# A change to a kernel

A Trainium2 kernel in raw Bass. Each change is traced through the code before it is run; then its result is given, and at the end why.

## The inputs

From the reference program:

~~~python
kernel_name = 'mk_adj_resnorm_d1_adj_r2_9b4b28'
_drawn_inputs = setup_inputs
def setup_inputs(seed: int=0):
    np.random.seed(seed)
    _w = jnp.asarray
    def _rec_inputs():
        import jax
        import jax.numpy as jnp
        _gk = jax.random.key(seed)
        x = -0.0005207 + 1.001 * jax.random.normal(jax.random.fold_in(_gk, 1), (4096, 128), jnp.float32)
        _a = jax.random.bernoulli(jax.random.fold_in(_gk, 2), 0.000976562, (4096, 4096))
        _a = jnp.logical_or(_a, jnp.eye(4096, dtype=bool))
        _af = _a.astype(jnp.float32)
        _af = _af * jax.random.uniform(jax.random.fold_in(_gk, 3), (4096, 4096), jnp.float32, 0.05, 1)
        adj = _af
        return (x, adj)
    x, adj = _rec_inputs()
    def _L0_gnn_setup():
        import jax, jax.numpy as jnp
        import numpy as np
        N, IN_DIM, HID = (4096, 128, 128)
        def _gcn_layer(x, adj, W, b):
            d_inv_sqrt = (jnp.sum(adj, axis=1) + 1e-09) ** (-0.5)
            msg = d_inv_sqrt[:, None] * adj * d_inv_sqrt[None, :] @ x
            return jax.nn.relu(msg @ W + b)
        key = jax.random.key(seed)
        ks = jax.random.split(key, 9)
        feature_x = jax.random.normal(ks[0], (N, IN_DIM), dtype=jnp.float32)
        spatial_x = jax.random.normal(ks[1], (N, IN_DIM), dtype=jnp.float32)
        adj = jax.random.uniform(ks[2], (N, N), dtype=jnp.float32)
        s_in = 1.0 / np.sqrt(IN_DIM)
        s_hid = 1.0 / np.sqrt(2 * HID)
        W_f = jax.random.uniform(ks[3], (IN_DIM, HID), dtype=jnp.float32, minval=-s_in, maxval=s_in)
        b_f = jax.random.uniform(ks[4], (HID,), dtype=jnp.float32, minval=-s_in, maxval=s_in)
        W_s = jax.random.uniform(ks[5], (IN_DIM, HID), dtype=jnp.float32, minval=-s_in, maxval=s_in)
        b_s = jax.random.uniform(ks[6], (HID,), dtype=jnp.float32, minval=-s_in, maxval=s_in)
        W_att = jax.random.uniform(ks[7], (2 * HID, 1), dtype=jnp.float32, minval=-s_hid, maxval=s_hid)
        b_att = jax.random.uniform(ks[8], (1,), dtype=jnp.float32, minval=-s_hid, maxval=s_hid)
        return {'feature_x': feature_x, 'spatial_x': spatial_x, 'adj': adj, 'W_f': W_f, 'b_f': b_f, 'W_s': W_s, 'b_s': b_s, 'W_att': W_att, 'b_att': b_att}
    _L0_gnn_all = _L0_gnn_setup()
    _L0_gnn_in = {k: v for k, v in _L0_gnn_all.items() if k in ('spatial_x', 'W_f', 'b_f', 'W_s', 'b_s', 'W_att', 'b_att')}
    del _L0_gnn_all
    return {'x': x, 'adj': adj, 'L0_gnn_spatial_x': _L0_gnn_in['spatial_x'], 'L0_gnn_W_f': _L0_gnn_in['W_f'], 'L0_gnn_b_f': _L0_gnn_in['b_f'], 'L0_gnn_W_s': _L0_gnn_in['W_s'], 'L0_gnn_b_s': _L0_gnn_in['b_s'], 'L0_gnn_W_att': _L0_gnn_in['W_att'], 'L0_gnn_b_att': _L0_gnn_in['b_att']}
def setup_inputs(seed=0):
    import zlib
    import numpy as np
    out = dict(_drawn_inputs(seed))
    spreads = {}
    factors = {'L0_gnn_b_f': 3.271, 'L0_gnn_b_s': 2.998, 'L0_gnn_W_att': 5.685}
    for name, (base, spread) in spreads.items():
        noise = np.random.default_rng([zlib.crc32(name.encode()), seed]).standard_normal(out[name].shape)
        drawn = base * np.exp(spread * noise) if base else spread * noise
        out[name] = jnp.asarray(drawn.astype(out[name].dtype))
    for name, factor in factors.items():
        out[name] = (out[name] * factor).astype(out[name].dtype)
    return out
~~~

## The kernel

This version passes the check below. Lines that stand in the diff are not repeated here, as marked.

~~~python
from contextlib import ExitStack
import concourse.bass as bass
from concourse import mybir
ALU = mybir.AluOpType
ACT = mybir.ActivationFunctionType
AX = mybir.AxisListType
F32 = mybir.dt.float32
F32R = mybir.dt.float32r
P = 128
IB = 512
GT = 4
RAWS = 3
# ... lines 13 to 25 stand in the diff
    H = W_f.shape[1]
    H2 = 2 * H
# ... lines 28 to 60 stand in the diff
    watt_v = W_att.rearrange("h a -> a h").to_broadcast([P, H2])
    batt_v = b_att.rearrange("(a h) -> a h", a=1).to_broadcast([P, 1])
    with ExitStack() as ctx:
        def sb(name, shape, dt=F32):
            return ctx.enter_context(nc.sbuf_tensor(name, shape, dt))
        def ps(name, shape, dt=F32):
            return ctx.enter_context(nc.psum_tensor(name, shape, dt))
        def sem(name):
            return ctx.enter_context(nc.semaphore(name))
        raw = sb("raw", [P, RAWS, BLK])
        nat = sb("nat", [P, NATS, N // 2])
        Ah = sb("Ah", [P, SPLITS, BLK], F32R)
        Al = sb("Al", [P, SPLITS, BLK], F32R)
        acc = sb("acc", [P, G, 2, IB])
        Yh = sb("Yh", [P, YRING, H2], F32R)
# ... lines 76 to 81 stand in the diff
        epsc = sb("epsc", [P, 1])
        Wfs = sb("Wfs", [P, H2])
# ... lines 84 to 103 stand in the diff
        Yl_ok = sem("Yl_ok")
        high_ok = sem("high_ok")
        low_ok = sem("low_ok")
        early_done = sem("early_done")
        half_done = sem("half_done")
        evac_ok = sem("evac_ok")
        w_ok = sem("w_ok")
        z_ok = sem("z_ok")
        relu_ok = sem("relu_ok")
        dif_ok = sem("dif_ok")
# ... lines 114 to 207 stand in the diff
                mm = pe.matmul(to, Yh[:, t % YRING, hs], low, start=False, stop=last)
# ... lines 209 to 250 stand in the diff
                if k >= SPLITS:
                    item_done(dve, k - SPLITS)
                for a, b in pieces(k):
                    raw_here(dve, k, a)
                    dve.wait_ge(high_ok, GT * k + b)
# ... lines 256 to 261 stand in the diff
                if r >= YRING:
                    item_done(dve, 8 * (r // GT - 1) - 1)
                dve.scalar_tensor_tensor(out=Yl[:, r % YRING, :], in0=xs[:, r, :], scalar=D[:, r:r + 1],
# ... lines 265 to 329 stand in the diff
                if k >= SPLITS:
                    item_done(act, k - SPLITS)
                for a, b in pieces(k):
# ... lines 333 to 422 stand in the diff
    from concourse.bass_utils import run_bass_kernel_spmd
# ... lines 424 to 435 stand in the diff
    args.append(nc.dram_tensor("out", inputs["x"].shape, F32, kind="ExternalOutput").ap())
    build(nc, *args)
    return run_bass_kernel_spmd(nc, [arrays], core_ids=[0]).results[0]["out"]
~~~

## The check

Each version is built for the chip and then run in the instruction-level simulator with its race detector on. The run must end, and the outputs must be finite and agree with the reference within bounds. A version can fail by a data race, a semaphore race, a deadlock, NaN or inf, wrong values, a read of memory that it has not written, or a refusal by the build. The simulator fills memory that was never written with NaN and refuses most reads of bytes that still belong to an earlier tile.

## Change 1, to the kernel above

~~~diff
--- before.py
+++ after.py
@@ -13,13 +13,36 @@
 SPLITS = 3
 NATS = 3
 YRING = 8
-ROWS = 6
+ROWS = 10
 def plan(T):
     G = T // GT
-    items = [[(g, t) for g in range(4)] for t in range(GT)]
-    items += [[(g, t) for t in range(GT)] for g in range(4, G)]
-    items += [[(g, s * GT + t) for t in range(GT)] for s in range(1, G) for g in range(G)]
-    return items
+    runs, items = [], []
+    def spread(gs, tiles):
+        new = [len(runs) + i for i in range(len(gs))]
+        runs.extend((g, tiles, i) for i, g in enumerate(gs))
+        items.extend([(e, t) for e in new] for t in tiles)
+    def column(gs, tiles):
+        new = [len(runs) + i for i in range(len(gs))]
+        runs.extend((g, tiles, i % 4) for i, g in enumerate(gs))
+        blocks = [(e, t) for e in new for t in tiles]
+        items.extend(blocks[i:i + 4] for i in range(0, len(blocks), 4))
+    low_gs, high_gs = list(range(4)), list(range(4, G))
+    for tiles in ([0, 1], [2, 3]):
+        spread(low_gs, tiles)
+        column(high_gs, tiles)
+    for s in range(1, G - 2):
+        tiles = list(range(s * GT, (s + 1) * GT))
+        if s <= 2:
+            spread(low_gs, tiles)
+            column(high_gs, tiles)
+        else:
+            column(low_gs + high_gs, tiles)
+    first = len(runs)
+    s6, s7 = list(range((G - 2) * GT, (G - 1) * GT)), list(range((G - 1) * GT, T))
+    runs.extend((g, s6 + s7, g % 3) for g in range(G))
+    order = [(0, s6), (1, s6), (0, s7), (1, s7)] + [(g, s) for g in range(2, G) for s in (s6, s7)]
+    items.extend([(first + g, t) for t in s] for g, s in order)
+    return runs, items
 def build(nc, At, adj, xs_in, W_f, W_s, b_f, b_s, W_att, b_att, out):
     N = adj.shape[0]
     F = W_f.shape[0]
@@ -28,33 +51,71 @@
     T = N // P
     G = T // GT
     assert F == P and H == P and T % GT == 0 and G == 8
-    items = plan(T)
+    runs, items = plan(T)
     K = len(items)
+    FINAL = K - 2 * G
+    FIRST_LAST = len(runs) - G
     BLK = GT * IB
-    def sum_of(k):
-        return 3 if k < 4 else k
-    def item_of(e):
-        return 3 if e < 4 else e
-    FINAL = K - G
-    def pair(e):
-        return e % 4 if e < FINAL else (e - FINAL) % 3
-    def before_in_pair(e):
-        return max((d for d in range(max(0, e - 4), e) if pair(d) == pair(e)), default=None)
-    def halves_at(k):
-        if k < 7:
-            return [(k + 1, 0), (k + 1, 1)]
-        n = 16 + (k - 7)
-        return [(n // 2, n % 2)] if n < 2 * T else []
-    def y_before(k):
-        rows = [r for r in range(1, T) if (r - 1 if r < 8 else 9 + 2 * (r - 8)) == k - 1]
-        return ([0] if k == 0 else []) + rows
-    NL = T
+    assert K == T * G // GT
+    def sweeps(k):
+        order, i = [], 0
+        while i < GT:
+            n = i
+            while n < GT and items[k][n][0] == items[k][i][0]:
+                n += 1
+            order += [(j, half) for half in range(2) for j in range(i, n)]
+            i = n
+        return order
+    done_no, last_signal, end_item = {}, {}, {}
+    for k in range(K):
+        for j, half in sweeps(k):
+            e, t = items[k][j]
+            if t == runs[e][1][-1]:
+                done_no[e, half] = len(done_no) + 1
+                last_signal[k] = ("half", len(done_no))
+                end_item[e] = k
+        j, half = sweeps(k)[-1]
+        e, t = items[k][j]
+        if t != runs[e][1][-1]:
+            last_signal[k] = ("early", 1 + sum(s == "early" for s, n in last_signal.values()))
+    evac_order = sorted(range(len(runs)), key=lambda e: done_no[e, 0])
+    evac_no = {e: i for i, e in enumerate(evac_order)}
+    ends = [end_item[FIRST_LAST + g] for g in range(G)]
+    def same_pair_before(e):
+        return max((evac_no[d] for d in range(e) if runs[d][2] == runs[e][2]), default=None)
+    def same_group_before(e):
+        return max((evac_no[d] for d in range(e) if runs[d][0] == runs[e][0]), default=None)
+    STEADY = 12
+    halves = {k: [] for k in range(K)}
+    for k, r in [(0, 0), (1, 1), (4, 2), (5, 3), (8, 4), (9, 5), (10, 6), (11, 7)]:
+        halves[k] = [(r, 0), (r, 1)]
+    n, k = 16, STEADY
+    while n < 2 * T:
+        for _ in range(2 if (k - STEADY) % 3 == 0 else 1):
+            if n < 2 * T:
+                halves[k].append((n // 2, n % 2))
+                n += 1
+        k += 1
+    def y_position(r):
+        whole = next(k for k in range(K) if (r, 1) in halves[k])
+        s = r // GT
+        if s < 2:
+            return whole
+        free = (s - 1) * G + 2 + (r % GT if s < G - 1 else 0)
+        return max(whole, free)
+    y_at = {k: [] for k in range(K)}
+    for r in range(T):
+        y_at[y_position(r)].append(r)
     H_F, H_S, H_ALL = slice(0, H), slice(H, H2), slice(0, H2)
-    Y_OUT, XS = slice(H2, H2 + F), slice(H2 + F, H2 + 2 * F)
-    L_GATE, L_Y, L_NORM = 1, 3, 5
+    Y_OUT = slice(H2, H2 + F)
+    L_MIX, L_JOIN, L_NORM = 4, 6, 7
+    TAIL = G - 1
+    def group_at(k, lag):
+        return next((g for g in range(G) if FINAL + (ends[g] - FINAL) + lag == k), None)
     At_v = At.rearrange("(k p c) -> k p c", p=P, c=BLK)
     adj_v = adj.rearrange("(r p) (h c) -> r h p c", p=P, h=2)
-    xs_v = xs_in.rearrange("(m t p) f -> m p t f", t=GT, p=P)
+    adj_q = adj.rearrange("(r p) (q c) -> r q p c", p=P, q=4)
+    xs_v = xs_in.rearrange("(m p t f) -> m p t f", p=P, t=GT, f=H2)
     out_v = out.rearrange("(r p) f -> r p f", p=P)
     bf_v = b_f.rearrange("(a h) -> a h", a=1).to_broadcast([P, H])
     bs_v = b_s.rearrange("(a h) -> a h", a=1).to_broadcast([P, H])
@@ -76,6 +137,7 @@
         Yl = sb("Yl", [P, YRING, H2], F32R)
         xs = sb("xs", [P, T, H2])
         rs = sb("rs", [P, T, 2])
+        rs0 = sb("rs0", [P, 6])
         dg = sb("dg", [P, T])
         D = sb("D", [P, T])
         mhalf = sb("mhalf", [P, 1])
@@ -84,20 +146,25 @@
         bias = sb("bias", [P, H2])
         watt = sb("watt", [P, H2])
         batt = sb("batt", [P, 1])
-        fin = sb("fin", [P, ROWS, 2 * H2])
+        fin = sb("fin", [P, ROWS, H2 + F])
         junk = sb("junk", [P, 2, H2])
+        dead = sb("dead", [P, H2])
         lg = sb("lg", [P, ROWS, 2])
         st6 = sb("st6", [P, 6])
-        mv = sb("mv", [P, ROWS, 4])
+        mv = sb("mv", [P, ROWS, 5])
         sums = ps("sums", [P, 4, 2, IB])
         raw_in = [sem(f"raw_in{i}") for i in range(RAWS)]
         raw0_in = [sem(f"raw0_in{i}") for i in range(GT)]
+        raw1_in = [sem(f"raw1_in{i}") for i in range(GT)]
         nat_in = [sem(f"nat_in{i}") for i in range(NATS)]
-        xs_sem = [sem(f"xs_in{i}") for i in range(2)]
+        nat0_in = [sem(f"nat0_in{i}") for i in range(4)]
+        x_first = sem("x_first")
+        xs_sem = [sem(f"xs_in{i}") for i in range(G)]
         const_in = sem("const_in")
         pool_const = sem("pool_const")
         rs_act = sem("rs_act")
         rs_dve = sem("rs_dve")
+        part_ok = sem("part_ok")
         dg_ok = sem("dg_ok")
         D_ok = sem("D_ok")
         Yh_ok = sem("Yh_ok")
@@ -114,94 +181,96 @@
         res_ok = sem("res_ok")
         hw_ok = sem("hw_ok")
         logit_ok = sem("logit_ok")
+        dlogit_ok = sem("dlogit_ok")
         gate_ok = sem("gate_ok")
         y_ok = sem("y_ok")
         stats_ok = sem("stats_ok")
         aggr_ok = sem("aggr_ok")
         vare_ok = sem("vare_ok")
         rstd_ok = sem("rstd_ok")
+        shift_ok = sem("shift_ok")
         norm_ok = sem("norm_ok")
         stored = sem("stored")
         block = ctx.enter_context(nc.Block())
         def item_done(eng, k):
-            if k < 3:
-                eng.wait_ge(early_done, k + 1)
-            else:
-                eng.wait_ge(half_done, 2 * (sum_of(k) + 1))
+            which, n = last_signal[k]
+            eng.wait_ge(half_done if which == "half" else early_done, n)
         def raw_here(eng, k, piece):
             if k == 0:
                 eng.wait_ge(raw0_in[piece], 16)
-            elif k % RAWS == 0:
-                eng.wait_ge(raw_in[0], 16 * (k // RAWS))
+            elif k == 1:
+                eng.wait_ge(raw1_in[piece], 16)
             else:
-                eng.wait_ge(raw_in[k % RAWS], 16 * (k // RAWS + 1))
+                slot = k % RAWS
+                before = 1 if slot < 2 else 0
+                eng.wait_ge(raw_in[slot], 16 * (k // RAWS + 1 - before))
         def pieces(k):
-            return [(i, i + 1) for i in range(GT)] if k == 0 else [(0, GT)]
+            return [(i, i + 1) for i in range(GT)] if k < 2 else [(0, GT)]
         def nat_here(eng, n):
-            eng.wait_ge(nat_in[n % NATS], 16 * (n // NATS + 1))
-        def nat_summed(eng, n):
-            if n == 1:
-                eng.wait_ge(rs_dve, 1)
+            slot = n % NATS
+            before = 1 if slot < 2 else 0
+            eng.wait_ge(nat_in[slot], 16 * (n // NATS + 1 - before))
+        def rows_summed(eng, n):
+            if n < 2:
+                eng.wait_ge(rs_act, 1 + n)
+                eng.wait_ge(rs_dve, 1 + n)
             else:
-                eng.wait_ge(rs_act, n if n > 1 else 1)
-        def rows_summed(eng, r):
-            eng.wait_ge(rs_act, 1 if r == 0 else 2 * r + 1)
-            if r == 0:
-                eng.wait_ge(rs_dve, 1)
-        rows_of = [(FINAL + u // GT, (items[FINAL + u // GT][0][0]) * GT + u % GT) for u in range(T)]
+                eng.wait_ge(rs_act, n + 1)
         @block.sync
         def _(sp):
             def load_item(k):
                 if k >= RAWS:
                     sp.wait_ge(low_ok, GT * (k - RAWS + 1))
-                if k == 0:
+                if k < 2:
                     for i in range(GT):
-                        sp.dma_start(raw[:, 0, i * IB:(i + 1) * IB],
-                                     At_v[0, :, i * IB:(i + 1) * IB]).then_inc(raw0_in[i], 16)
+                        sp.dma_start(raw[:, k, i * IB:(i + 1) * IB],
+                                     At_v[k, :, i * IB:(i + 1) * IB]).then_inc((raw0_in, raw1_in)[k][i], 16)
                 else:
                     sp.dma_start(raw[:, k % RAWS, :], At_v[k]).then_inc(raw_in[k % RAWS], 16)
             def load_half(r, h):
                 n = 2 * r + h
+                if r == 0:
+                    for q in (2 * h, 2 * h + 1):
+                        sp.dma_start(nat[:, h, (q % 2) * (N // 4):(q % 2 + 1) * (N // 4)],
+                                     adj_q[0, q]).then_inc(nat0_in[q], 16)
+                    return
                 if n >= NATS:
-                    nat_summed(sp, n - NATS)
+                    rows_summed(sp, n - NATS)
                 sp.dma_start(nat[:, n % NATS, :], adj_v[r, h]).then_inc(nat_in[n % NATS], 16)
             def load_x(m):
-                if m >= 2:
-                    sp.wait_ge(xs_sem[m % 2], 16 * (m // 2))
-                sp.dma_start(xs[:, m * GT:(m + 1) * GT, :], xs_v[m]).then_inc(xs_sem[m % 2], 16)
-            load_half(0, 0)
-            load_half(0, 1)
-            load_x(0)
+                sp.dma_start(xs[:, m * GT:(m + 1) * GT, :], xs_v[m]).then_inc(xs_sem[m], 16)
             for k in range(K):
+                for r, h in halves[k]:
+                    load_half(r, h)
+                if k == 0:
+                    sp.dma_start(xs[:, 0:1, :], xs_v[0, :, 0:1, :]).then_inc(x_first, 16)
+                if k == 1:
+                    sp.dma_start(xs[:, 1:GT, :], xs_v[0, :, 1:GT, :]).then_inc(xs_sem[0], 16)
                 load_item(k)
-                for r, h in halves_at(k):
-                    load_half(r, h)
-                if k == 2:
+                if k == 6:
                     load_x(1)
-                if k == 5:
+                if k % G == 3 and k > G and k // G + 1 < G:
+                    load_x(k // G + 1)
+                if k == 3 * G:
                     sp.dma_start(Wfs[:, 0:H], W_f).then_inc(const_in, 16)
                     sp.dma_start(Wfs[:, H:H2], W_s).then_inc(const_in, 16)
                     sp.dma_start(bias[:, 0:H], bf_v).then_inc(const_in, 16)
                     sp.dma_start(bias[:, H:H2], bs_v).then_inc(const_in, 16)
                     sp.dma_start(watt[:, :], watt_v).then_inc(const_in, 16)
                     sp.dma_start(batt[:, :], batt_v).then_inc(const_in, 16)
-                if k % G == 4 and k > G and k // G + 1 < G:
-                    load_x(k // G + 1)
-            for u in range(T):
-                r = rows_of[u][1]
-                sp.wait_ge(norm_ok, u + 1)
+            for r in range(T):
+                sp.wait_ge(norm_ok, r + 1)
                 sp.dma_start(out_v[r], xs[:, r, 0:F]).then_inc(stored, 16)
             sp.wait_ge(stored, 16 * T)
         @block.tensor
         def _(pe):
-            def block_of(k, i, half):
-                g, t = items[k][i]
-                e = sum_of(k) if k >= 4 else g
-                first = i == 0 if k >= 4 else k == 0
-                last = i == GT - 1 if k >= 4 else k == 3
-                to = sums[:, pair(e), half, :]
+            def block_of(k, j, half):
+                e, t = items[k][j]
+                g, tiles, pair = runs[e]
+                first, last = t == tiles[0], t == tiles[-1]
+                to = sums[:, pair, half, :]
                 hs = slice(half * H, (half + 1) * H)
-                cols = slice(i * IB, (i + 1) * IB)
+                cols = slice(j * IB, (j + 1) * IB)
                 high, low = Ah[:, k % SPLITS, cols], Al[:, k % SPLITS, cols]
                 pe.matmul(to, Yh[:, t % YRING, hs], high, start=first, stop=False)
                 pe.matmul(to, Yl[:, t % YRING, hs], high, start=False, stop=False)
@@ -209,42 +278,38 @@
                 if last:
                     mm.then_inc(half_done, 1)
                 return mm
-            def weigh(u):
-                k, r = rows_of[u]
-                g = r // GT
-                if u % GT == 0:
-                    pe.wait_ge(evac_ok, 2 * (k + 1))
-                if u >= 2:
-                    pe.wait_ge(z_ok, u - 1)
-                cols = slice((r % GT) * P, (r % GT + 1) * P)
-                for half in range(2):
-                    mm = pe.matmul(sums[:, 3, u % 2, half * H:(half + 1) * H], acc[:, g, half, cols],
-                                   Wfs[:, half * H:(half + 1) * H], start=True, stop=True)
-                mm.then_inc(w_ok, 1)
+            def weigh(g):
+                pe.wait_ge(evac_ok, 2 * (evac_no[FIRST_LAST + g] + 1))
+                if g >= 1:
+                    pe.wait_ge(z_ok, GT * g)
+                for q in range(GT):
+                    for half in range(2):
+                        mm = pe.matmul(sums[:, 3, q // 2, (q % 2) * H2 + half * H:(q % 2) * H2 + (half + 1) * H],
+                                       acc[:, g, half, q * P:(q + 1) * P],
+                                       Wfs[:, half * H:(half + 1) * H], start=True, stop=True)
+                    mm.then_inc(w_ok, 1)
+            started = set()
             for k in range(K):
-                pe.wait_ge(Yl_ok, max(t for g, t in items[k]) + 1)
-                if k >= 4:
-                    old = before_in_pair(k)
-                    pe.wait_ge(evac_ok, 2 * (old + 1))
+                pe.wait_ge(Yl_ok, max(t for e, t in items[k]) + 1)
                 if k == FINAL:
                     pe.wait_ge(const_in, 16 * 6)
-                if k < 4:
-                    for i in range(GT):
-                        pe.wait_ge(low_ok, GT * k + i + 1)
-                        for half in range(2):
-                            mm = block_of(k, i, half)
-                    if k < 3:
-                        mm.then_inc(early_done, 1)
-                else:
+                if k >= 2:
                     pe.wait_ge(low_ok, GT * (k + 1))
-                    for half in range(2):
-                        for i in range(GT):
-                            block_of(k, i, half)
-                if k > FINAL:
-                    for u in range((k - 1 - FINAL) * GT, (k - FINAL) * GT):
-                        weigh(u)
-            for u in range(T - GT, T):
-                weigh(u)
+                for j, half in sweeps(k):
+                    if k < 2 and half == 0:
+                        pe.wait_ge(low_ok, GT * k + j + 1)
+                    e = items[k][j][0]
+                    if e not in started:
+                        started.add(e)
+                        if same_pair_before(e) is not None:
+                            pe.wait_ge(evac_ok, 2 * (same_pair_before(e) + 1))
+                    mm = block_of(k, j, half)
+                if last_signal[k][0] == "early":
+                    mm.then_inc(early_done, 1)
+                g = group_at(k, 1)
+                if g is not None:
+                    weigh(g)
+            weigh(TAIL)
         @block.vector
         def _(dve):
             def low(k):
@@ -256,6 +321,8 @@
                     dve.tensor_tensor(Al[:, k % SPLITS, a * IB:b * IB], raw[:, k % RAWS, a * IB:b * IB],
                                       Ah[:, k % SPLITS, a * IB:b * IB],
                                       ALU.subtract).then_inc(low_ok, b - a)
+                    if k < 2 and a == 0:
+                        y_low(k)
             def y_low(r):
                 dve.wait_ge(Yh_ok, r + 1)
                 dve.wait_ge(D_ok, r + 1)
@@ -265,65 +332,77 @@
                                          in1=Yh[:, r % YRING, :].bitcast(F32), op0=ALU.mult,
                                          op1=ALU.subtract).then_inc(Yl_ok, 1)
             def evacuate(e):
-                g = items[item_of(e)][e if e < 4 else 0][0]
+                g, tiles, pair = runs[e]
                 for half in range(2):
-                    dve.wait_ge(half_done, 2 * e + half + 1)
-                    if e < G:
-                        dve.tensor_copy(acc[:, g, half, :], sums[:, pair(e), half, :]).then_inc(evac_ok, 1)
+                    dve.wait_ge(half_done, done_no[e, half])
+                    if same_group_before(e) is None:
+                        dve.tensor_copy(acc[:, g, half, :], sums[:, pair, half, :]).then_inc(evac_ok, 1)
                     else:
-                        dve.wait_ge(evac_ok, 2 * (e - G) + half + 1)
-                        dve.tensor_tensor(acc[:, g, half, :], sums[:, pair(e), half, :], acc[:, g, half, :],
+                        dve.wait_ge(evac_ok, 2 * same_group_before(e) + half + 1)
+                        dve.tensor_tensor(acc[:, g, half, :], sums[:, pair, half, :], acc[:, g, half, :],
                                           ALU.add).then_inc(evac_ok, 1)
-            def affine(u):
-                r = rows_of[u][1]
-                dve.wait_ge(w_ok, u + 1)
-                if u == 0:
+            def affine(r):
+                q = r % GT
+                dve.wait_ge(w_ok, 2 * (r // 2 + 1))
+                if r == 0:
                     dve.wait_ge(const_in, 16 * 6)
-                if u >= ROWS:
-                    dve.wait_ge(norm_ok, u - ROWS + 1)
-                dve.scalar_tensor_tensor(out=fin[:, u % ROWS, H_ALL], in0=sums[:, 3, u % 2, 0:H2],
+                if r >= ROWS:
+                    dve.wait_ge(norm_ok, r - ROWS + 1)
+                dve.scalar_tensor_tensor(out=fin[:, r % ROWS, H_ALL],
+                                         in0=sums[:, 3, q // 2, (q % 2) * H2:(q % 2 + 1) * H2],
                                          scalar=D[:, r:r + 1], in1=bias[:, :], op0=ALU.mult,
                                          op1=ALU.add).then_inc(z_ok, 1)
-            def join(u):
-                f = fin[:, u % ROWS, :]
-                dve.wait_ge(gate_ok, u + 1)
-                dve.wait_ge(dif_ok, u + 1)
-                dve.wait_ge(res_ok, u + 1)
-                dve.scalar_tensor_tensor(out=f[:, Y_OUT], in0=f[:, Y_OUT], scalar=lg[:, u % ROWS, 1:2],
-                                         in1=f[:, XS], op0=ALU.mult, op1=ALU.add).then_inc(y_ok, 1)
-                dve.wait_ge(y_ok, u + 1)
-                if u >= 1:
-                    dve.wait_ge(aggr_ok, u)
+            def tail_logit(r):
+                dve.wait_ge(relu_ok, r + 1)
+                if r > T - GT:
+                    dve.wait_ge(dlogit_ok, r - (T - GT))
+                dve.scalar_tensor_tensor(out=dead[:, :], in0=fin[:, r % ROWS, H_ALL], scalar=0.0,
+                                         in1=watt[:, :], op0=ALU.add, op1=ALU.mult,
+                                         accum_out=lg[:, r % ROWS, 0:1]).then_inc(dlogit_ok, 1)
+            def join(r):
+                f = fin[:, r % ROWS, :]
+                dve.wait_ge(gate_ok, r + 1)
+                dve.wait_ge(dif_ok, r + 1)
+                dve.wait_ge(res_ok, r + 1)
+                dve.scalar_tensor_tensor(out=f[:, Y_OUT], in0=f[:, Y_OUT], scalar=lg[:, r % ROWS, 1:2],
+                                         in1=xs[:, r, 0:F], op0=ALU.mult, op1=ALU.add).then_inc(y_ok, 1)
+                dve.wait_ge(y_ok, r + 1)
+                if r >= 1:
+                    dve.wait_ge(aggr_ok, r)
                 dve.bn_stats(st6[:, :], f[:, Y_OUT]).then_inc(stats_ok, 1)
-                dve.wait_ge(stats_ok, u + 1)
-                dve.bn_aggr(mv[:, u % ROWS, 0:2], st6[:, :]).then_inc(aggr_ok, 1)
-            def normalise(u):
-                r = rows_of[u][1]
-                dve.wait_ge(rstd_ok, u + 1)
-                dve.tensor_scalar(xs[:, r, 0:F], fin[:, u % ROWS, Y_OUT], mv[:, u % ROWS, 0:1],
-                                  mv[:, u % ROWS, 3:4], ALU.subtract, ALU.mult).then_inc(norm_ok, 1)
-            def beside(slot):
-                if slot < T:
-                    affine(slot)
-                if 0 <= slot - L_Y < T:
-                    join(slot - L_Y)
-                if 0 <= slot - L_NORM < T:
-                    normalise(slot - L_NORM)
-            nat_here(dve, 1)
-            dve.tensor_reduce(rs[:, 0, 1:2], nat[:, 1, :], AX.X, ALU.add).then_inc(rs_dve, 1)
-            for k in range(K + 3):
+                dve.wait_ge(stats_ok, r + 1)
+                dve.bn_aggr(mv[:, r % ROWS, 0:2], st6[:, :]).then_inc(aggr_ok, 1)
+            def of_group(g):
+                return range(g * GT, (g + 1) * GT)
+            for q in (1, 3):
+                dve.wait_ge(nat0_in[q], 16)
+                dve.tensor_reduce(rs0[:, q:q + 1], nat[:, q // 2, N // 4:N // 2], AX.X,
+                                  ALU.add).then_inc(rs_dve, 1)
+            for k in range(K + 2):
                 if k < K:
                     low(k)
-                for r in y_before(k):
-                    y_low(r)
-                for e in range(K):
-                    if item_of(e) == k - 2:
+                    for r in y_at[k]:
+                        if r >= 2:
+                            y_low(r)
+                g = group_at(k, L_MIX)
+                if g is not None:
+                    for r in of_group(g):
+                        affine(r)
+                for e in evac_order:
+                    if end_item[e] == k - 2:
                         evacuate(e)
-                if FINAL + 3 <= k:
-                    for u in range((k - 3 - FINAL) * GT, (k - 2 - FINAL) * GT):
-                        beside(u)
-            for slot in range(T, T + L_NORM):
-                beside(slot)
+                g = group_at(k, L_JOIN)
+                if g is not None:
+                    for r in of_group(g):
+                        join(r)
+            for r in of_group(TAIL):
+                affine(r)
+                join(r - GT)
+            for r in of_group(TAIL):
+                tail_logit(r)
+                if r > T - GT:
+                    join(r - 1)
+            join(T - 1)
         @block.scalar
         def _(act):
             def high(k):
@@ -333,90 +412,126 @@
                     raw_here(act, k, a)
                     act.activation(Ah[:, k % SPLITS, a * IB:b * IB], raw[:, k % RAWS, a * IB:b * IB],
                                    ACT.Copy).then_inc(high_ok, b - a)
+                    if k < 2 and a == 0:
+                        y_high(k)
             def row_sum(r, h):
                 n = 2 * r + h
+                if r == 0:
+                    act.wait_ge(nat0_in[2 * h], 16)
+                    act.activation(nat[:, h, 0:N // 4], nat[:, h, 0:N // 4], ACT.Copy,
+                                   accum_out=rs0[:, 2 * h:2 * h + 1]).then_inc(rs_act, 1)
+                    return
                 nat_here(act, n)
                 act.activation(nat[:, n % NATS, :], nat[:, n % NATS, :], ACT.Copy,
                                accum_out=rs[:, r, h:h + 1]).then_inc(rs_act, 1)
             def y_high(r):
-                m = r // GT
                 act.wait_ge(D_ok, r + 1)
-                act.wait_ge(xs_sem[m % 2], 16 * (m // 2 + 1))
+                if r == 0:
+                    act.wait_ge(x_first, 16)
+                else:
+                    act.wait_ge(xs_sem[r // GT], 16)
                 if r >= YRING:
                     item_done(act, 8 * (r // GT - 1) - 1)
                 act.activation(Yh[:, r % YRING, :], xs[:, r, :], ACT.Copy,
                                scale=D[:, r:r + 1]).then_inc(Yh_ok, 1)
-            def relu(u):
-                act.wait_ge(z_ok, u + 1)
-                act.activation(fin[:, u % ROWS, H_ALL], fin[:, u % ROWS, H_ALL], ACT.Relu).then_inc(relu_ok, 1)
-            def gate(u):
-                act.wait_ge(hw_ok, u + 1)
-                if u >= 2:
-                    act.wait_ge(logit_ok, u - 1)
-                act.activation(junk[:, u % 2, :], fin[:, u % ROWS, H_ALL], ACT.Copy,
-                               accum_out=lg[:, u % ROWS, 0:1]).then_inc(logit_ok, 1)
-                act.wait_ge(logit_ok, u + 1)
-                act.activation(lg[:, u % ROWS, 1:2], lg[:, u % ROWS, 0:1], ACT.Sigmoid,
+            def relu(r):
+                act.wait_ge(z_ok, r + 1)
+                act.activation(fin[:, r % ROWS, H_ALL], fin[:, r % ROWS, H_ALL], ACT.Relu).then_inc(relu_ok, 1)
+            def gate(r):
+                if r < T - GT:
+                    act.wait_ge(hw_ok, r + 1)
+                    if r >= 2:
+                        act.wait_ge(logit_ok, r - 1)
+                    act.activation(junk[:, r % 2, :], fin[:, r % ROWS, H_ALL], ACT.Copy,
+                                   accum_out=lg[:, r % ROWS, 0:1]).then_inc(logit_ok, 1)
+                    act.wait_ge(logit_ok, r + 1)
+                else:
+                    act.wait_ge(dlogit_ok, r - (T - GT) + 1)
+                act.activation(lg[:, r % ROWS, 1:2], lg[:, r % ROWS, 0:1], ACT.Sigmoid,
                                bias=batt[:, :]).then_inc(gate_ok, 1)
-            def beside(slot):
-                if slot < T:
-                    relu(slot)
-                if 0 <= slot - L_GATE < T:
-                    gate(slot - L_GATE)
-            row_sum(0, 0)
-            for k in range(K + 3):
-                if k == 0:
-                    high(0)
-                    y_high(0)
-                elif k < K:
+            def normalise(r):
+                act.wait_ge(shift_ok, r + 1)
+                act.activation(xs[:, r, 0:F], fin[:, r % ROWS, Y_OUT], ACT.Identity,
+                               bias=mv[:, r % ROWS, 4:5], scale=mv[:, r % ROWS, 3:4]).then_inc(norm_ok, 1)
+            def of_group(g):
+                return range(g * GT, (g + 1) * GT)
+            for k in range(K + 2):
+                if k < K:
+                    for r, h in halves[k]:
+                        row_sum(r, h)
                     high(k)
-                    for r in y_before(k):
-                        y_high(r)
-                if k < K:
-                    for r, h in halves_at(k):
-                        row_sum(r, h)
+                    for r in y_at[k]:
+                        if r >= 2:
+                            y_high(r)
                 if k == FINAL:
                     act.wait_ge(const_in, 16 * 6)
-                if FINAL + 3 <= k:
-                    for u in range((k - 3 - FINAL) * GT, (k - 2 - FINAL) * GT):
-                        beside(u)
-            for slot in range(T, T + L_GATE):
-                beside(slot)
+                g = group_at(k, L_NORM)
+                if g is not None:
+                    for r in of_group(g):
+                        normalise(r)
+                g = group_at(k, L_JOIN - 1)
+                if g is not None:
+                    for r in of_group(g):
+                        gate(r)
+                g = group_at(k, L_MIX)
+                if g is not None:
+                    for r in of_group(g):
+                        relu(r)
+            for r in of_group(TAIL):
+                gate(r - GT)
+                relu(r)
+            for r in of_group(TAIL):
+                normalise(r - GT)
+                gate(r)
+            for r in of_group(TAIL):
+                normalise(r)
         @block.gpsimd
         def _(pool):
             def degree(r):
-                rows_summed(pool, r)
+                rows_summed(pool, 2 * r + 1)
                 pool.tensor_scalar(dg[:, r:r + 1], rs[:, r, 0:1], rs[:, r, 1:2], 1e-9,
                                    ALU.add, ALU.add).then_inc(dg_ok, 1)
                 pool.wait_ge(dg_ok, r + 1)
                 pool.tensor_tensor(D[:, r:r + 1], dg[:, r:r + 1], mhalf[:, :], ALU.pow).then_inc(D_ok, 1)
-            def mix(u):
-                r = rows_of[u][1]
-                f = fin[:, u % ROWS, :]
-                pool.wait_ge(relu_ok, u + 1)
+            def degree_of_first():
+                rows_summed(pool, 0)
+                pool.tensor_scalar(rs0[:, 4:5], rs0[:, 0:1], rs0[:, 1:2], 1e-9,
+                                   ALU.add, ALU.add).then_inc(part_ok, 1)
+                rows_summed(pool, 1)
+                pool.wait_ge(part_ok, 1)
+                pool.tensor_scalar(dg[:, 0:1], rs0[:, 2:3], rs0[:, 3:4], rs0[:, 4:5],
+                                   ALU.add, ALU.add).then_inc(dg_ok, 1)
+                pool.wait_ge(dg_ok, 1)
+                pool.tensor_tensor(D[:, 0:1], dg[:, 0:1], mhalf[:, :], ALU.pow).then_inc(D_ok, 1)
+            def mix(r):
+                f = fin[:, r % ROWS, :]
+                pool.wait_ge(relu_ok, r + 1)
                 pool.tensor_tensor(f[:, Y_OUT], f[:, H_F], f[:, H_S], ALU.subtract).then_inc(dif_ok, 1)
-                pool.tensor_tensor(f[:, XS], xs[:, r, 0:F], f[:, H_S], ALU.add).then_inc(res_ok, 1)
-                pool.wait_ge(dif_ok, u + 1)
-                pool.wait_ge(res_ok, u + 1)
-                pool.tensor_tensor(f[:, H_ALL], f[:, H_ALL], watt[:, :], ALU.mult).then_inc(hw_ok, 1)
-            def deviation(u):
-                pool.wait_ge(aggr_ok, u + 1)
-                pool.tensor_tensor(mv[:, u % ROWS, 2:3], mv[:, u % ROWS, 1:2], epsc[:, :],
-                                   ALU.add).then_inc(vare_ok, 1)
-                pool.wait_ge(vare_ok, u + 1)
-                pool.tensor_tensor(mv[:, u % ROWS, 3:4], mv[:, u % ROWS, 2:3], mhalf[:, :],
-                                   ALU.pow).then_inc(rstd_ok, 1)
+                pool.tensor_tensor(xs[:, r, 0:F], xs[:, r, 0:F], f[:, H_S], ALU.add).then_inc(res_ok, 1)
+                if r < T - GT:
+                    pool.wait_ge(dif_ok, r + 1)
+                    pool.wait_ge(res_ok, r + 1)
+                    pool.tensor_tensor(f[:, H_ALL], f[:, H_ALL], watt[:, :], ALU.mult).then_inc(hw_ok, 1)
+            def deviation(r):
+                m = mv[:, r % ROWS, :]
+                pool.wait_ge(aggr_ok, r + 1)
+                pool.tensor_tensor(m[:, 2:3], m[:, 1:2], epsc[:, :], ALU.add).then_inc(vare_ok, 1)
+                pool.wait_ge(vare_ok, r + 1)
+                pool.tensor_tensor(m[:, 3:4], m[:, 2:3], mhalf[:, :], ALU.pow).then_inc(rstd_ok, 1)
+                pool.wait_ge(rstd_ok, r + 1)
+                pool.tensor_scalar(m[:, 4:5], m[:, 0:1], m[:, 3:4], -1.0, ALU.mult, ALU.mult).then_inc(shift_ok, 1)
             pool.memset(mhalf[:, :], -0.5).then_inc(pool_const, 1)
             pool.memset(epsc[:, :], 1e-5).then_inc(pool_const, 1)
             pool.wait_ge(pool_const, 2)
-            for r in range(T):
+            degree_of_first()
+            for r in range(1, T):
                 degree(r)
             pool.wait_ge(const_in, 16 * 6)
-            for slot in range(T + L_Y):
+            for slot in range(T + GT):
                 if slot < T:
                     mix(slot)
-                if slot >= L_Y:
-                    deviation(slot - L_Y)
+                if slot >= GT:
+                    deviation(slot - GT)
 def kernel(**inputs):
     import numpy as np
     import concourse.bacc as bacc
@@ -424,12 +539,15 @@
     nc = bacc.Bacc("TRN2", target_bir_lowering=False, num_devices=1)
     adj = np.ascontiguousarray(inputs["adj"])
     T = adj.shape[0] // P
-    At = np.empty((T // GT * (T // GT), P, GT, IB), adj.dtype)
-    for k, blocks in enumerate(plan(T)):
-        for i, (g, t) in enumerate(blocks):
-            At[k, :, i, :] = adj[g * IB:(g + 1) * IB, t * P:(t + 1) * P].T
-    arrays = {"in_At": At.reshape(-1), "in_adj": adj,
-              "in_xs": np.concatenate([inputs["x"], inputs["L0_gnn_spatial_x"]], axis=1)}
+    runs, items = plan(T)
+    At = np.empty((len(items), P, GT, IB), adj.dtype)
+    for k, blocks in enumerate(items):
+        for j, (e, t) in enumerate(blocks):
+            g = runs[e][0]
+            At[k, :, j, :] = adj[g * IB:(g + 1) * IB, t * P:(t + 1) * P].T
+    both = np.concatenate([inputs["x"], inputs["L0_gnn_spatial_x"]], axis=1)
+    both = both.reshape(T // GT, GT, P, -1).transpose(0, 2, 1, 3)
+    arrays = {"in_At": At.reshape(-1), "in_adj": adj, "in_xs": np.ascontiguousarray(both).reshape(-1)}
     for name in ["W_f", "W_s", "b_f", "b_s", "W_att", "b_att"]:
         arrays[f"in_{name}"] = np.ascontiguousarray(inputs[f"L0_gnn_{name}"])
     args = [nc.dram_tensor(name, a.shape, F32, kind="ExternalInput").ap() for name, a in arrays.items()]
~~~

### Trace

1. The hunks in order.
 - Constants and `plan`: ROWS 6 to 10; `plan` returns `runs` and `items`.
 - `build` head: `sweeps`, `done_no`, `last_signal`, `ends`, `halves`, `y_at`, the lags `L_MIX, L_JOIN, L_NORM = 4, 6, 7`, `group_at`, new views.
 - Buffers: `rs0`, `dead`, narrower `fin`, wider `mv`; semaphores `raw1_in`, `nat0_in`, `x_first`, eight `xs_in`, `part_ok`, `dlogit_ok`, `shift_ok`.
 - Wait helpers and sync queue: loads and stores in row order.
 - Tensor: accumulation by run, `weigh(g)` on pair 3.
 - Vector: quarter sums, `affine`, `tail_logit`, `join`.
 - Scalar: quarter sums, `y_high`, `gate`, `normalise` (moved here).
 - Pool: `degree_of_first`, `mix` in place on `xs`, `deviation` with a shift.
 - Host: layouts of `At` and `xs`.

2. Plan, with T=32, G=8. Tiles 0,1 give items 0,1 (spread, runs 0-3) and 2,3 (column, runs 4-7). Tiles 2,3 give items 4-7. s=1 to 5 give 8 items each, 8-47. The final runs 56-63 take items 48 (g0,s6), 49 (g1,s6), 50 (g0,s7), 51 (g1,s7), then two items per group. K=64, matching the assert, and FINAL=48. `ends` = 50, 51, 53, 55, 57, 59, 61, 63.

3. Are PSUM accumulations kept apart? `sums` is 8 banks, one per (pair, half). Item 0 opens pairs 0-3; item 2 starts runs 4 and 5 on pairs 0 and 1 after `evac_ok` for runs 0 and 1. Vector evacuates those at k=3, where `low(3)` needs only item 0. Runs 56 and 57 interleave on pairs 0 and 1, separate banks. Pair 3 is last used by run 55 (item 47), evacuated before run 56, and `weigh(0)` waits for run 56's evacuation. Closed.

4. Do counts agree? The two halves of a run finish consecutively, so `done_no[e,0]` is 2*evac_no+1. Item 0 gives early 1, item 4 early 2, items 8-10 early 3-5. `item_done` reads the same table, and the signal sits on the item's last matmul; the Trainium skill's TensorE page says matmuls complete in program order. Closed.

5. Loads. Raw item 3, slot 0: `16 * (1 + 1 - 1)` = 16, its first increment, since item 0 used `raw0_in`. Item 2, slot 2: 16. Nat n=3, slot 0: 16; n=2, slot 2: 16. Load n=3 waits for both quarter sums of slot 0 (`rs_act` 1, `rs_dve` 1). At k=15, n=20 and 21 wait for sums 17 and 18, made at k=12 and 13. Closed.

6. Y ring. Positions are 0,1,4,5,8,9,10,11,12,14,15,17,18,20,21,23,26-29,34-37,42-45, then 50 for rows 28-31, so the counts stay in row order. Item 50 needs `Yl_ok` 32, and vector at k=50 has `low(50)` waiting on item 47 only. Row 12 is used at k=18 while `load_x(3)` is issued at k=19: does sync reach it? It needs `low(16)` and sum 23 (k=17), both earlier. `load_x(7)` at k=51 needs `low(48)`. Closed by `sp.wait_ge(low_ok, GT * (k - RAWS + 1))`.

7. First row. Quarters 0 and 2 go to scalar, 1 and 3 to vector, in disjoint columns. `rs0[:, 0:4]` is written before `degree_of_first` reads it, behind `rows_summed(pool, 0)` and `(pool, 1)`. `rs[:, 0]` is no longer read. The Pool operands are all SBUF. Closed.

8. Space per partition: raw, nat, Ah, Al 4 x 24576 = 98304; acc 32768; Yh and Yl 16384; xs 32768; fin 15360; junk 2048; dead 1024; weights, bias and watt 3072; small ones under 1.5 KiB. About 203,000 bytes, under the limit of about 208 KiB by more than 5 KiB.

9. `weigh` on the tensor queue. `weigh(1)` after item 52 needs `z_ok` 4, from `affine` of group 0 at vector k=54, whose `low(54)` waits on item 51. `weigh(3)` after item 56 needs `z_ok` 12, from vector k=57, whose low waits on item 54. `weigh(6)` after item 62 needs 24, from k=63, whose low waits on item 60. No cycle. `affine(0)` waits `w_ok` 2, so a bank is not read while q=1 writes it.

10. Group schedule, loops `range(K + 2)`, so k ends at 65.
 - Vector affine (lag 4): groups 0-6 at 54,55,57,59,61,63,65; tail does group 7.
 - Vector join (lag 6): groups 0-5 at 56,57,59,61,63,65; tail does 6 and 7.
 - Scalar relu (lag 4): groups 0-6; tail does 7.
 - Scalar gate (lag 5): groups 0-5 at 55,56,58,60,62,64; tail does 6 and 7.
 - Scalar normalise (lag 7): 57,58,60,62,64 for groups 0-4. Group 5 needs 59+7 = 66, outside the loop.
 Does the tail supply group 5? Its calls are `normalise(r - GT)` and `normalise(r)` for r = 28..31, rows 24-27 and 28-31. Rows 20-23 are never normalised by any queue.

11. What depends on that? After the scalar loop `norm_ok` is 20. `affine(r)` waits `dve.wait_ge(norm_ok, r - ROWS + 1)`. Group 2 (k=57) needs up to 2, and scalar normalises group 0 at k=57 before its relu. Group 3 needs up to 6 (8 available by k=58), group 4 up to 10 (12 by k=60), group 5 up to 14 (16 by k=62), group 6 up to 18 (20 by k=64). All these pass.
 Vector tail: `affine(28)` needs 19, passes; `join(24)`; `affine(29)` needs 20, passes; `join(25)`; `affine(30)` needs 21.
 Scalar tail: gate(24), relu(28), gate(25), relu(29), gate(26), then `relu(30)`, which waits `z_ok` 31, the increment of `affine(30)`. Its next `normalise` comes only after this whole loop.
 Vector waits for scalar's 21st `norm_ok`; scalar waits for vector's 31st `z_ok`. This is a cycle independent of timing. Sync also waits for `norm_ok` 21 to store row 20, and at most 28 increments exist in the program.

12. Could Pool stop earlier? `deviation(r)` follows `mix(r+4)`. Normalise of group 1 at k=58 needs relu of group 2 at k=57; group 2 at k=60 needs relu of group 3 at k=59. These pass, as does `gate(24)`, which needs `mix(24)` after the group 6 relu at k=65.

13. In-place `xs` by `mix`: the last y reads are at k=50, before any `z_ok`; `join` waits `res_ok`, and `normalise` follows `shift_ok`, behind `aggr_ok`. `tail_logit` orders `dead` by `dlogit_ok`. No race found ahead of the stop.

14. Weighing: the only fault found is the missing group 5 in the scalar loop, and it is certain on every schedule. The forecast is a hang in the tail, with vector at `affine(30)`, scalar at `relu(30)` and sync at the store of row 20.

Verdict before the run: it deadlocks (chance of passing: 3 in 100).

### Result

The version deadlocked.

~~~text
DeadlockException: Deadlock detected!
simulate(): machine quiescent with 19 timeline(s) still parked — deadlock:
  core 0 I-3285: parked on SemWait { wait: SyncWait { sync_type: semaphore, id: 156, ant_name: Some("norm_ok"), wait_mode: sem_ge_imm, wait_value: Some(21), wait_reg: None }, receive_overhead_ns: 7 }
  core 0 I-368: parked on SemWait { wait: SyncWait { sync_type: semaphore, id: 156, ant_name: Some("norm_ok"), wait_mode: sem_ge_imm, wait_value: Some(21), wait_reg: None }, receive_overhead_ns: 0 }
  core 0 I-4040: parked on SemWait { wait: SyncWait { sync_type: semaphore, id: 142, ant_name: Some("z_ok"), wait_mode: sem_ge_imm, wait_value: Some(31), wait_reg: None }, receive_overhead_ns: 8 }
  core 0 I-4542: parked on SemWait { wait: SyncWait { sync_type: semaphore, id: 143, ant_name: Some("relu_ok"), wait_mode: sem_ge_imm, wait_value: Some(31), wait_reg: None }, receive_overhead_ns: 35 }
[cut]
~~~

## Trying a fix

Steps 10 and 11 found it: group 5's `normalise` is missing. The `norm_ok` 21 waits fit vector's `affine(30)` and sync's row 20 store; `z_ok` 31 fits scalar's `relu(30)`, `relu_ok` 31 Pool's `mix(30)`. The list is cut after four.

~~~diff
--- before.py
+++ after.py
@@ -478,4 +478,6 @@
                     for r in of_group(g):
                         relu(r)
+            for r in of_group(TAIL - 2):
+                normalise(r)
             for r in of_group(TAIL):
                 gate(r - GT)
~~~

Rows 20 to 23 now bring `norm_ok` to 24 before `relu(28)`; `affine(31)` needs 22. The new calls need `shift_ok` up to 24, from Pool after `mix(27)`, whose relu ran at k=65, and vector's group 5 `join`, whose gates ran at k=64. No new cycle appears. A longer loop would instead repeat group 6's gate at k=66. Values and races in the previously unreached tail, `tail_logit` above all, remain the risk. Chance of passing: 84 in 100.

The patched version passed the check.

The run confirms that supplying rows 20 to 23 ends the stop, and that the tail it hid, `tail_logit` included, passes the check; the patched version was not run on a chip. This cures the fault. `gate(24)` and `relu(28)` now stand behind all four new calls, though `affine(30)`, for which `relu(30)` waits, needs only rows up to 20. A longer scalar loop would also do if group 6's gate were kept from repeating.

## Why change 1 failed

The deciding rule is the code's own semaphore arithmetic: a wait is met only if enough increments can come without anything that the wait itself holds back. A chip would hang too: the Trainium skill's page on debugging hangs names unsatisfiable semaphore waits as a cause. Before the change, vector's `beside` took `normalise` by a running slot number, and `range(T, T + L_NORM)` carried that number on until the last row was done, so no row fell between loop and tail.

The trace in hindsight. The forecast was right. Step 10 decided it by placing group 5's normalise outside the loop, and step 11 then derived the exact waits that the message shows. Its supply of 20 after the loop and total of 28 recount correctly from five groups plus eight tail rows. Step 11 also foresaw the sync queue waiting. The wait on `relu_ok` is Pool's consequence of the same stop, which the trace did not list. The stop at precisely these values agrees with steps 9 and 12, which found no earlier cycle. Step 14 names no second fault, and the patched version, which differs only by the missing calls, passes.

To carry over. When per-row work moves to a loop with a lag and a hand-written tail, list for each queue which groups the loop reaches and which the tail adds, and check that the union is every row in order. Then compare the semaphore supply with the ring-reuse wait at each row, in the loop and in the tail.
